# A change to a kernel

A Trainium2 kernel in Tile for eight cores. Each change is traced through the code before it is run; then its result is given, and at the end why.

## The inputs

From the reference program:

~~~python
kernel_name = 'mk_cond_resid_d2_seqx_r4_b4075b'
~~~

The reference program's inputs, by name, type and shape, before any split over the cores:

~~~text
x: bfloat16 [64, 64, 256]
cond_1024: bfloat16 [64, 256]
L0_cond_weight: bfloat16 [512, 512]
L0_cond_bias: bfloat16 [512]
L1_cond_gate_w: bfloat16 [768, 4]
L1_cond_gate_b: bfloat16 [4]
L1_cond_time_w: bfloat16 [256, 8]
L1_cond_time_b: bfloat16 [8]
L1_cond_ew1: bfloat16 [4, 256, 1024]
L1_cond_eb1: bfloat16 [4, 1024]
L1_cond_ew2: bfloat16 [4, 1024, 256]
L1_cond_eb2: bfloat16 [4, 256]
L1_cond_sw1: bfloat16 [256, 1024]
L1_cond_sb1: bfloat16 [1024]
L1_cond_sw2: bfloat16 [1024, 256]
L1_cond_sb2: bfloat16 [256]
~~~

## The kernel

This version passes the check below. Lines that stand in the diff are not repeated here, as marked.

~~~python
import numpy as np
from contextlib import ExitStack
import concourse.bass as bass
from concourse import mybir
from concourse.libnrt import PhysicalAddress
from concourse.replica_groups import get_dma_mask_from_physical, logical_to_physical_core_id
BF = mybir.dt.bfloat16
F32 = mybir.dt.float32
ALU = mybir.AluOpType
ACT = mybir.ActivationFunctionType
ENG = mybir.EngineType
AX = mybir.AxisListType
TB = 8
T = 64
# ... lines 15 to 26 stand in the diff
def kernel(tc, ins, outs):
    nc = tc.nc
    out = outs[0]
    ng = len(GROUPS)
    with ExitStack() as es:
        cp = es.enter_context(tc.sbuf_pool(name="const", bufs=1))
        wk = es.enter_context(tc.sbuf_pool(name="work", bufs=2))
        x = ins["x"]
# ... lines 35 to 60 stand in the diff
        nc.sync.dma_start(out=rows[0:32, :], in_=ins["L1_cond_eb1"][:, :].rearrange("e (c p) -> (e c) p", p=128))
        nc.sync.dma_start(out=rows[32:40, :], in_=ins["L1_cond_sb1"][:].rearrange("(c p) -> c p", p=128))
        nc.sync.dma_start(out=rows[40:48, :], in_=ins["L1_cond_eb2"][:, :].rearrange("e (c p) -> (e c) p", p=128))
        nc.sync.dma_start(out=rows[48:50, :], in_=ins["L1_cond_sb2"][:].rearrange("(c p) -> c p", p=128))
        w1 = [cp.tile([128, 2, 1024], BF, name=f"w1_{e}") for e in range(5)]
        w2 = [cp.tile([128, 8, U], BF, name=f"w2_{e}") for e in range(5)]
        for e in (4, 0, 1, 3, 2):
            a, b = (ins["L1_cond_sw1"][:, :], ins["L1_cond_sw2"][:, :]) if e == 4 else (ins["L1_cond_ew1"][e, :, :], ins["L1_cond_ew2"][e, :, :])
# ... lines 69 to 74 stand in the diff
        nc.gpsimd.dma_start(out=tw[:], in_=ins["L1_cond_time_w"][:, :].rearrange("(k p) e -> p k e", p=128))
# ... lines 76 to 220 stand in the diff
        def mod_act():
            nc.scalar.activation(out=th[:], in_=hflat, func=ACT.Tanh, scale=0.5)
# ... lines 223 to 247 stand in the diff
                clock[0] = t
                par = t % 2
                for k in range(2):
                    rhs = H0[:, k, :] if t == 0 else hist[:, t - 1, k * TB:(k + 1) * TB, 3]
                    for q in range(2):
                        for j in range(2):
                            col = j * 256 + q * 128
                            nc.tensor.matmul(R[j][q][:, t, :], lhsT=w0[:, 2 + k, col:col + 128], rhs=rhs,
                                             start=False, stop=True, skip_group_check=True)
                for q in range(2):
                    nc.scalar.activation(out=D0[q][par][:, :, 2], in_=R[0][q][:, t, :], func=ACT.Tanh, scale=0.5)
                    nc.scalar.activation(out=D1[par][:, q * TB:(q + 1) * TB, 0:4:3].rearrange("p i j -> p j i"),
                                         in_=R[1][q][:, t, None, :].to_broadcast([128, 2, TB]), func=ACT.Tanh)
                for q in range(2):
                    nc.vector.tensor_tensor_scan(out=hist[:, t, q * TB:(q + 1) * TB, :].rearrange("p i j -> p (i j)"),
                                                 data0=D0[q][par][:].rearrange("p i j -> p (i j)"),
                                                 data1=D1[par][:, q * TB:(q + 1) * TB, :].rearrange("p i j -> p (i j)"),
                                                 initial=0.0, op0=ALU.mult, op1=ALU.add)
# ... lines 266 to 343 stand in the diff
                for lo, hi in regions[e]:
                    lo, hi = max(lo, b * 128), min(hi, b * 128 + 128)
                    if lo < hi:
                        nt = (hi - lo) // TB
                        v = lambda a: a[:, :, lo:hi].rearrange("p k (t b) -> p k t b", b=TB)
                        nc.vector.tensor_tensor(out=v(prod[e]), in0=v(ysb[e]), in1=wv[:, e, None, None, :].to_broadcast([128, 2, nt, TB]), op=ALU.mult)
        def combine(b):
            po = ps.tile([128, U], F32, name="l2")
            terms = [base] + prod
            for k in range(2):
                for i, a in enumerate(terms):
# ... lines 355 to 383 stand in the diff
                route = {}
                root = PhysicalAddress.from_phys(logical_to_physical_core_id(arm.logical - rank))
                if rank:
                    mask = get_dma_mask_from_physical(arm.pa.phys, root.phys)
                    engines = [i for i in range(16) if mask >> i & 1]
                    for b in range(4):
                        moves = []
                        for j, i in enumerate(engines):
                            moves.append(bass.RemoteDMATransfer(
                                pieces=[([bass.Src(mine[b][8 * t:8 * t + 8, :])],
                                         [bass.Dst(rx[b][8 * rank:8 * rank + 8, t, :], rid=arm.pa.rid, pnc=root.pnc, write_sem=cc.sems[b].sem)])
                                        for t in range(j, 16, len(engines))], dma_engine_mask=1 << i))
                        cc.remote_dma_fused(moves)
                else:
                    cc.wait_entry_barrier(synchronizes=[r[:] for r in rx])
                    n = sum(get_dma_mask_from_physical(logical_to_physical_core_id(arm.logical + r), root.phys).bit_count() for r in range(1, 8))
# ... lines 400 to 406 stand in the diff
~~~

## The check

Each version is built for the chip and then run in the instruction-level simulator with its race detector on. The run must end, and the outputs must be finite and agree with the reference within bounds. A version can fail by a data race, a semaphore race, a deadlock, NaN or inf, wrong values, a read of memory that it has not written, or a refusal by the build. The simulator fills memory that was never written with NaN and refuses most reads of bytes that still belong to an earlier tile. Tile gives a tile its slot at its first write; tiles of one tag take their slots in the order in which the code first writes them, while other ready work may be reordered; a deadlock over slots is found when the kernel is built. The race detector takes semaphore waits and drains, with what follows from them, as order. Queue order serves between TensorE's matmuls and transposes, except in the row-tile case below; on another engine it does not order a compute instruction's write after an earlier compute instruction's read, whatever the distance. It also counts as data races, when nothing orders them, two engines on one PSUM bank and 32-partition quadrant, reads included; two matmuls from different row tiles of one tiling mode into one bank and quadrant; and two Pool instructions in which different Q7 cores both read or both write the same 16 partitions, the cores being counted from each operand's start partition. A wait on an engine's compute instruction covers its earlier compute instructions. Most reads of SBUF or PSUM bytes last written under another tensor's name are refused, padding included.

## Change 1, to the kernel above

~~~diff
--- before.py
+++ after.py
@@ -15,12 +15,14 @@
 U = 256
 E = 4
 HEAD = 21
-GROUPS = [(0, 11), (11, 21), (21, 32), (32, 42), (42, 49), (49, 56), (56, 64)]
-WINDOW = 560.0
+GROUPS = [(t, t + 8) for t in range(0, 64, 8)]
+N = 64
+WINDOW = 585.0
+MM = 27.5
 def live(g):
     t0, t1 = GROUPS[g]
-    region = 0 if t1 <= HEAD else 1 if t1 <= 2 * HEAD else 2
-    return [[0, 1, 3], [0, 2, 3], [0, 1, 2, 3]][region], region
+    drop = (2,) if t1 <= HEAD else (1,) if t0 >= HEAD and t1 <= 2 * HEAD else ()
+    return [e for e in (0, 1, 3, 2) if e not in drop]
 def input_shard_spec():
     ax = ("core_a", "core_b", "hbm")
     return {"x": (ax, None, None), "cond_1024": (ax, None)}
@@ -35,26 +37,33 @@
         xtok = cp.tile([128, 4, U], BF, name="xtok")
         w0 = cp.tile([128, 4, 512], BF, name="w0")
         w0d = ins["L0_cond_weight"][:, :].rearrange("(k p) n -> p k n", p=128)
-        h0 = cp.tile([128, U], BF, name="h0")
-        brow = cp.tile([128, 512], BF, name="brow")
+        h0 = cp.tile([TB, U], BF, name="h0")
+        brow = cp.tile([2, 512], BF, name="brow")
         rows = cp.tile([128, 128], BF, name="rows")
         def load_x(g, eng):
             eng.dma_start(out=xtok[:, g, :], in_=x[:, 16 * g:16 * g + 16, :].rearrange("b t u -> t b u"))
         nc.sync.dma_start(out=w0[:, 2:4, :], in_=w0d[:, 2:4, :])
-        load_x(0, nc.scalar)
-        nc.sync.dma_start(out=w0[:, 0:2, :], in_=w0d[:, 0:2, :])
-        nc.vector.memset(h0[:], 0.0)
-        nc.scalar.dma_start(out=h0[0:TB, :], in_=ins["cond_1024"][:, :])
-        nc.vector.memset(brow[:], 0.0)
+        nc.scalar.dma_start(out=w0[:, 0:2, :], in_=w0d[:, 0:2, :])
+        load_x(0, nc.sync)
+        nc.scalar.dma_start(out=h0[:], in_=ins["cond_1024"][:, :])
         nc.vector.memset(brow[0:1, 0:256], 1.0)
+        nc.vector.memset(brow[0:1, 256:512], 0.0)
         nc.scalar.dma_start(out=brow[1:2, :], in_=ins["L0_cond_bias"][None, :])
         nc.scalar.preload_act_table_set("gelu_apprx_tanh_and_others")
         ident = cp.tile([128, 128], BF, name="ident")
+        warm = cp.tile([128, 512], BF, name="warm")
+        nc.gpsimd.memset(warm[:], 0.0)
         nc.gpsimd.memset(ident[:], 1.0)
         nc.gpsimd.affine_select(out=ident[:], in_=ident[:], compare_op=ALU.is_equal, fill=0.0, base=0,
                                 pattern=[[-1, 128]], channel_multiplier=1)
-        ones = cp.tile([128, 384], BF, name="ones")
+        ones = cp.tile([2, 128], BF, name="ones")
         nc.gpsimd.memset(ones[:], 1.0)
+        D0 = [[cp.tile([128, 8, 4], F32, name=f"d0_{q}{i}") for i in range(2)] for q in range(2)]
+        for q in range(2):
+            for i in range(2):
+                nc.gpsimd.memset(D0[q][i][:, :, 0], 0.0)
+                nc.gpsimd.memset(D0[q][i][:, :, 1], -1.0)
+                nc.gpsimd.memset(D0[q][i][:, :, 3], 1.0)
         for g in range(1, 4):
             load_x(g, nc.sync)
         nc.vector.memset(rows[:], 0.0)
@@ -69,6 +78,8 @@
             nc.sync.dma_start(out=w1[e][:], in_=a.rearrange("(k p) n -> p k n", p=128))
             nc.sync.dma_start(out=w2[e][:], in_=b.rearrange("(k p) n -> p k n", p=128))
         rx = [cp.tile([64, 16, U], BF, name=f"rx{b}") for b in range(4)]
+        for b in range(4):
+            nc.sync.dma_start(out=rx[b][:], in_=warm[0:64, None, 0:U].to_broadcast([64, 16, U]))
         gw = cp.tile([128, 6, E], BF, name="gw")
         nc.gpsimd.dma_start(out=gw[:], in_=ins["L1_cond_gate_w"][:, :].rearrange("(a p) e -> p a e", p=128))
         tw = cp.tile([128, 2, 8], BF, name="tw")
@@ -76,145 +87,157 @@
         gb = cp.tile([128, 12], BF, name="gb")
         nc.gpsimd.dma_start(out=gb[:, 0:4], in_=ins["L1_cond_gate_b"][None, :].broadcast_to([128, 4]))
         nc.gpsimd.dma_start(out=gb[:, 4:12], in_=ins["L1_cond_time_b"][None, :].broadcast_to([128, 8]))
-        xT = cp.tile([128, 2, T * TB], BF, name="xT")
+        GT = cp.tile([128, 4, 2, E], BF, name="GT")
+        gs = cp.tile([128, 6, E], F32, name="gs")
+        nc.gpsimd.tensor_scalar(out=gs[:, 0:2, :], in0=gw[:, 0:2, :], scalar1=1.0 / 64, scalar2=None, op0=ALU.mult)
+        nc.gpsimd.tensor_scalar(out=gs[:, 2:6, :], in0=gw[:, 2:6, :], scalar1=1.0 / 43, scalar2=None, op0=ALU.mult)
+        nc.gpsimd.tensor_tensor(out=GT[:, 0], in0=gs[:, 0:2, :], in1=gs[:, 2:4, :], op=ALU.add)
+        nc.gpsimd.tensor_tensor(out=GT[:, 1], in0=gs[:, 0:2, :], in1=gs[:, 4:6, :], op=ALU.add)
+        nc.gpsimd.tensor_tensor(out=gs[:, 0:2, :], in0=gs[:, 0:2, :], in1=gs[:, 2:4, :], op=ALU.add)
+        nc.gpsimd.tensor_tensor(out=GT[:, 2], in0=gs[:, 0:2, :], in1=gs[:, 4:6, :], op=ALU.add)
+        nc.gpsimd.tensor_scalar(out=GT[:, 3], in0=GT[:, 2], scalar1=0.5, scalar2=None, op0=ALU.mult)
+        xT = cp.tile([128, T, 2, TB], BF, name="xT")
         hT0 = cp.tile([128, 2, TB], BF, name="hT0")
+        H0 = cp.tile([128, 2, TB], BF, name="H0")
         eb2T = cp.tile([128, 10], F32, name="eb2T")
-        D0 = [[cp.tile([128, 8, 4], F32, name=f"d0_{q}{i}") for i in range(2)] for q in range(2)]
         D1 = [cp.tile([128, 16, 4], F32, name=f"d1_{i}") for i in range(2)]
         hist = cp.tile([128, T, 16, 4], BF, name="hist")
-        x1T = [cp.tile([128, 2, (t1 - t0) * TB], BF, name=f"x1T{g}") for g, (t0, t1) in enumerate(GROUPS)]
+        x1T = cp.tile([128, T, 2, TB], BF, name="x1T")
         base = cp.tile([128, 2, T * TB], BF, name="base")
         ysb = [cp.tile([128, 2, T * TB], BF, name=f"y{e}") for e in range(E)]
         prod = [cp.tile([128, 2, T * TB], BF, name=f"pr{e}") for e in range(E)]
-        Sg = [cp.tile([128, 16], F32, name=f"S{r}") for r in range(3)]
         mine = [cp.tile([128, U], BF, name=f"mine{b}") for b in range(4)]
-        for q in range(2):
-            for i in range(2):
-                nc.gpsimd.memset(D0[q][i][:, :, 0], 0.0)
-                nc.gpsimd.memset(D0[q][i][:, :, 1], -1.0)
-                nc.gpsimd.memset(D0[q][i][:, :, 3], 1.0)
+        S = cp.tile([128, 5, 16], BF, name="S")
         nc.gpsimd.memset(prod[2][:, :, 0:HEAD * TB], 0.0)
         nc.gpsimd.memset(prod[1][:, :, HEAD * TB:2 * HEAD * TB], 0.0)
-        for b in range(4):
-            nc.gpsimd.memset(rx[b][:], 0.0)
         pR = es.enter_context(tc.psum_pool(name="pR", bufs=1))
         ps = es.enter_context(tc.psum_pool(name="ps", bufs=2))
         R = [[pR.tile([128, T, TB], F32, name=f"R{j}{q}") for q in range(2)] for j in range(2)]
-        def xpose(g):
+        act_q, dve_q, pe_q = [], [], []
+        clock = [0]
+        held = {"l1": 0, "l2": 0}
+        def xpose(g, cut):
             p = ps.tile([128, 2, 128], BF, name="l2")
+            held["l2"] += 1
             for k in range(2):
                 nc.tensor.transpose(p[:, k, :], xtok[:, g, k * 128:(k + 1) * 128], ident[:])
-            nc.vector.tensor_copy(xT[:, :, g * 128:(g + 1) * 128], p[:])
-        p = ps.tile([128, 2, 128], BF, name="l1")
-        for k in range(2):
-            nc.tensor.transpose(p[:, k, :], h0[:, k * 128:(k + 1) * 128], ident[:])
-        nc.vector.tensor_copy(hT0[:], p[:, :, 0:TB])
-        H0 = cp.tile([128, 2, TB], BF, name="H0")
-        nc.vector.tensor_scalar(out=H0[:], in0=hT0[:], scalar1=2.0, scalar2=None, op0=ALU.mult)
-        hflat = hT0[:].rearrange("p k b -> p (k b)")
-        nc.vector.tensor_copy(D1[0][:, :, 1:3], hflat[:, :, None].to_broadcast([128, 16, 2]))
-        nc.vector.tensor_scalar(out=w0[:, 2:4, :], in0=w0[:, 2:4, :], scalar1=0.5, scalar2=None, op0=ALU.mult)
-        xpose(0)
+            def copy(c0, c1):
+                nc.vector.tensor_copy(xT[:, 16 * g + c0 // TB:16 * g + c1 // TB, :, :].rearrange("p t k b -> p k t b"), p[:, :, c0:c1].rearrange("p k (t b) -> p k t b", b=TB))
+                if c1 == 128:
+                    held["l2"] -= 1
+            for c0, c1 in zip((0,) + cut, cut + (128,)):
+                dve_q.append((200.0, lambda c0=c0, c1=c1: copy(c0, c1)))
         def pre(j, q, t0, t1, first):
             o = R[j][q][:, t0:t1, :]
             col = slice(j * 256 + q * 128, j * 256 + q * 128 + 128)
-            for i, (lhsT, rhs) in enumerate(((w0[:, 0, col], xT[:, 0, t0 * TB:t1 * TB]), (w0[:, 1, col], xT[:, 1, t0 * TB:t1 * TB]),
+            res = []
+            for i, (lhsT, rhs) in enumerate(((w0[:, 0, col], xT[:, t0:t1, 0, :]), (w0[:, 1, col], xT[:, t0:t1, 1, :]),
                                              (brow[:, col], ones[:, 0:(t1 - t0) * TB]))):
-                nc.tensor.matmul(o, lhsT=lhsT, rhs=rhs, start=first and i == 0, stop=False, skip_group_check=True)
-        for q in range(2):
-            for j in range(2):
-                pre(j, q, 0, 16, True)
-        act_q, dve_q, pe_q = [], [], []
-        clock = [0]
-        held = {"l1": 0, "l2": 0}
+                res.append(((t1 - t0) * TB / 2.4 + 3, always,
+                            lambda i=i, lhsT=lhsT, rhs=rhs: nc.tensor.matmul(o, lhsT=lhsT, rhs=rhs, start=first and i == 0, stop=False, skip_group_check=True)))
+            return res
+        always = lambda: True
+        free = lambda slot: lambda: held[slot] < 2
+        wp = ps.tile([128, 512], F32, name="l1")
+        def keep_warm(n):
+            for _ in range(n):
+                nc.tensor.matmul(wp[:], lhsT=warm[:, 0:128], rhs=warm[:], start=True, stop=True)
+        with tc.manual_schedule(engines={ENG.PE, ENG.DVE}):
+            keep_warm(8)
+            nc.vector.tensor_scalar(out=w0[:, 2:4, :], in0=w0[:, 2:4, :], scalar1=0.5, scalar2=None, op0=ALU.mult)
+            xpose(0, (32,))
+            p = ps.tile([128, 2, TB], BF, name="l2")
+            for k in range(2):
+                nc.tensor.transpose(p[:, k, :], h0[:, k * 128:(k + 1) * 128], ident[0:TB, 0:TB])
+            dve_q.pop(0)[1]()
+            nc.vector.tensor_scalar(out=H0[:], in0=p[:], scalar1=2.0, scalar2=None, op0=ALU.mult)
+            nc.vector.tensor_copy(D1[0][:, :, 1:3], p[:].rearrange("p k b -> p (k b)")[:, :, None].to_broadcast([128, 16, 2]))
+            dve_q.append((80.0, lambda: nc.vector.tensor_copy(hT0[:], p[:])))
+            hflat = hT0[:].rearrange("p k b -> p (k b)")
+            for q in range(2):
+                for j in range(2):
+                    for _, _, go in pre(j, q, 0, 4, True):
+                        go()
         def ffn(g):
             t0, t1 = GROUPS[g]
-            n = (t1 - t0) * TB
-            cpb = 8 if n <= 64 else 4
-            mm = max(27.0, n / 2.4 + 1)
+            s = slice(t0 * TB, t1 * TB)
             hs, p1, p2, done = {}, {}, {}, {}
-            def l1(e, c0, c1):
+            def bias(e, h):
                 def go():
-                    if c0 == 0:
-                        hs[e] = wk.tile([128, 8, 128], BF, name="hs", bufs=3)
-                        done[e] = []
-                    if c0 % cpb == 0:
+                    if h == 0:
                         held["l1"] += 1
-                        p1[e] = ps.tile([128, cpb, n], F32, name="l1")
-                        r0 = e * 8 + c0
-                        nc.tensor.matmul(p1[e][:], lhsT=rows[:], rhs=ident[:, r0:r0 + cpb, None].to_broadcast([128, cpb, n]),
-                                         start=True, stop=False, skip_group_check=True)
-                    pt = p1[e]
-                    for c in range(c0, c1):
-                        for k in range(2):
-                            nc.tensor.matmul(pt[:, c % cpb, :], lhsT=w1[e][:, k, c * 128:c * 128 + 128], rhs=x1T[g][:, k, :],
-                                             start=False, stop=(k == 1), skip_group_check=True)
-                    if c1 % cpb == 0:
-                        b0 = c1 - cpb
+                        hs[e] = wk.tile([128, 8, N], BF, name="hs", bufs=4)
+                        p1[e] = ps.tile([128, 8, N], F32, name="l1")
+                    r0 = e * 8 + 2 * h
+                    nc.tensor.matmul(p1[e][:, 2 * h:2 * h + 2, :], lhsT=rows[:], rhs=ident[:, r0:r0 + 2, None].to_broadcast([128, 2, N]),
+                                     start=(h == 0), stop=False, skip_group_check=True)
+                return (57.0, free("l1") if h == 0 else always, go)
+            def l1(e, c, k):
+                def go():
+                    nc.tensor.matmul(p1[e][:, c, :], lhsT=w1[e][:, k, c * 128:c * 128 + 128], rhs=x1T[:, t0:t1, k, :],
+                                     start=False, stop=(k == 1), skip_group_check=True)
+                    if c == 7 and k == 1:
                         def gelu():
                             held["l1"] -= 1
-                            nc.scalar.activation(out=hs[e][:, b0:b0 + cpb, 0:n], in_=pt[:], func=ACT.Gelu_apprx_tanh)
-                            done[e].append(clock[0])
-                        act_q.append((cpb * n * 0.84 + 55, gelu))
-                return (8 * mm + (cpb * n / 2.4 if c0 % cpb == 0 else 0), lambda: c0 % cpb != 0 or held["l1"] < 2, go)
-            def l2(e, m):
+                            nc.scalar.activation(out=hs[e][:], in_=p1[e][:], func=ACT.Gelu_apprx_tanh)
+                            done[e] = clock[0]
+                        act_q.append((480.0, gelu))
+                return (MM, always, go)
+            def l2(e, m, c):
                 def ready():
-                    return len(done.get(e, ())) == 8 // cpb and done[e][-1] < clock[0] and (m == 1 or held["l2"] < 2)
+                    return c > 0 or (done.get(e, 99999) < clock[0] and (m == 1 or held["l2"] < 2))
                 def go():
-                    if m == 0:
+                    if m == 0 and c == 0:
                         held["l2"] += 1
-                        p2[e] = ps.tile([128, 2, n], F32, name="l2")
+                        p2[e] = ps.tile([128, 2, N], F32, name="l2")
                     pt = p2[e]
-                    for c in range(8):
-                        nc.tensor.matmul(pt[:, m, :], lhsT=w2[e][:, c, m * 128:m * 128 + 128], rhs=hs[e][:, c, 0:n], start=(c == 0), stop=(c == 7))
-                    if m == 1:
+                    nc.tensor.matmul(pt[:, m, :], lhsT=w2[e][:, c, m * 128:m * 128 + 128], rhs=hs[e][:, c, :], start=(c == 0), stop=(c == 7))
+                    if m == 1 and c == 7:
                         def evac():
                             held["l2"] -= 1
-                            s = slice(t0 * TB, t1 * TB)
-                            for k in range(2):
-                                if e == 4:
-                                    nc.vector.scalar_tensor_tensor(out=base[:, k, s], in0=pt[:, k, :], scalar=eb2T[:, 8 + k:9 + k], in1=x1T[g][:, k, :],
+                            todo[t0 // 16] -= 1
+                            if e == 4:
+                                for k in range(2):
+                                    nc.vector.scalar_tensor_tensor(out=base[:, k, s].rearrange("p (t b) -> p t b", b=TB), in0=pt[:, k, :].rearrange("p (t b) -> p t b", b=TB), scalar=eb2T[:, 8 + k:9 + k], in1=x1T[:, t0:t1, k, :],
                                                                    op0=ALU.add, op1=ALU.add)
-                                else:
-                                    nc.vector.tensor_scalar(out=ysb[e][:, k, s], in0=pt[:, k, :], scalar1=eb2T[:, 2 * e + k:2 * e + k + 1], scalar2=None,
-                                                            op0=ALU.add)
-                        dve_q.append(evac)
-                return (8 * mm, ready, go)
-            order = [4] + live(g)[0]
+                            else:
+                                nc.vector.tensor_tensor(out=ysb[e][:, :, s], in0=pt[:], in1=eb2T[:, 2 * e:2 * e + 2, None].to_broadcast([128, 2, N]), op=ALU.add)
+                        dve_q.append((260.0 if e == 4 else 200.0, evac))
+                return (MM, ready, go)
+            order = [4] + live(g)
             res = []
             for i in range(len(order) + 1):
                 if i < len(order):
-                    res += [l1(order[i], 0, 4), l1(order[i], 4, 8)]
+                    res += [bias(order[i], h) for h in range(4)]
+                    res += [l1(order[i], c, k) for c in range(8) for k in range(2)]
                 if i > 0:
-                    res += [l2(order[i - 1], 0), l2(order[i - 1], 1)]
+                    res += [l2(order[i - 1], m, c) for m in range(2) for c in range(8)]
             return res
+        todo = [2 + len(live(2 * b)) + len(live(2 * b + 1)) for b in range(4)]
         def run_pe(budget):
-            while pe_q and budget > 0 and pe_q[0][1]():
+            while pe_q and budget > 0.6 * pe_q[0][0] and pe_q[0][1]():
                 cost, _, go = pe_q.pop(0)
                 go()
                 budget -= cost
             return budget
-        def run_act(n_ready, budget):
-            while act_q and n_ready > 0 and budget > 0:
-                cost, go = act_q.pop(0)
+        def run_q(q, n_ready, budget):
+            while q and n_ready > 0 and budget > 0:
+                if q[0][0] > budget + 60:
+                    break
+                cost, go = q.pop(0)
                 go()
                 n_ready -= 1
                 budget -= cost
         def x1_of(g):
-            t0, t1 = GROUPS[g]
-            for k in range(2):
-                nc.vector.scalar_tensor_tensor(out=x1T[g][:, k, :].rearrange("p (t b) -> p t b", b=TB),
-                                               in0=hist[:, t0:t1, k * TB:(k + 1) * TB, 3], scalar=0.5,
-                                               in1=xT[:, k, t0 * TB:t1 * TB].rearrange("p (t b) -> p t b", b=TB),
-                                               op0=ALU.mult, op1=ALU.add)
-        seen = set()
-        def sums(g):
-            r = live(g)[1]
-            dst = Sg[r] if r not in seen else wk.tile([128, 16], F32, name="sg")
-            nc.vector.reduce_sum(dst[:].rearrange("p (k b) -> p k b", b=TB), x1T[g][:].rearrange("p k (t b) -> p k b t", b=TB), axis=AX.X)
-            if r in seen:
-                nc.vector.tensor_tensor(out=Sg[r][:], in0=Sg[r][:], in1=dst[:], op=ALU.add)
-            seen.add(r)
+            s = slice(8 * g, 8 * g + 8)
+            nc.vector.scalar_tensor_tensor(out=x1T[:, s].rearrange("p t k b -> p (t k b)"), in0=hist[:, s, :, 3].rearrange("p t j -> p (t j)"), scalar=0.5,
+                                           in1=xT[:, s].rearrange("p t k b -> p (t k b)"), op0=ALU.mult, op1=ALU.add)
+        def region_sum(i, a, t0, t1):
+            with nc.allow_low_precision(reason="fp32 sums, rounded once as matmul operands"):
+                nc.vector.reduce_sum(S[:, i, :], a[:, t0:t1].rearrange("p t k b -> p (k b) t"), axis=AX.X)
+        def last_sum():
+            with nc.allow_low_precision(reason="fp32 sums, rounded once as matmul operands"):
+                nc.vector.reduce_sum(S[:, 4, :], hist[:, 56:62, :, 3].rearrange("p t j -> p j t"), axis=AX.X)
         smod = cp.tile([128, 8, TB], F32, name="smod")
         silu = cp.tile([128, 2, TB], BF, name="silu")
         th = cp.tile([128, 16], F32, name="th")
@@ -223,25 +246,50 @@
         def mod_dve():
             nc.vector.tensor_scalar(out=th[:], in0=th[:], scalar1=0.5, scalar2=0.5, op0=ALU.mult, op1=ALU.add)
             nc.vector.tensor_tensor(out=silu[:].rearrange("p k b -> p (k b)"), in0=th[:], in1=hflat, op=ALU.mult)
-        def mod_pe():
+        pm = []
+        def mod_pe(j):
+            if j == 0:
+                held["l2"] += 1
+                pm.append(ps.tile([128, 8, TB], F32, name="l2"))
+            for k in range(2):
+                nc.tensor.matmul(pm[0][:, j, :], lhsT=tw[:, k, j:j + 1].to_broadcast([128, 128]), rhs=silu[:, k, :], start=(k == 0), stop=(k == 1))
+            if j == 7:
+                def fin():
+                    held["l2"] -= 1
+                    nc.vector.tensor_tensor(out=smod[:], in0=pm[0][:], in1=gb[:, 4:12, None].to_broadcast([128, 8, TB]), op=ALU.add)
+                g2 = cp.tile([128, 4, TB], F32, name="g2")
+                dve_q.append((140.0, fin))
+                dve_q.append((80.0, lambda: nc.vector.tensor_scalar(out=smod[:, 0:4, :], in0=smod[:, 0:4, :], scalar1=1.0, scalar2=None, op0=ALU.add)))
+                dve_q.append((200.0, lambda: nc.vector.tensor_tensor(out=g2[:], in0=smod[:, 0:4, :], in1=gb[:, 0:4, None].to_broadcast([128, 4, TB]), op=ALU.mult)))
+                dve_q.append((200.0, lambda: nc.vector.tensor_tensor(out=smod[:, 4:8, :], in0=smod[:, 4:8, :], in1=g2[:], op=ALU.add)))
+        def rows_pe():
             held["l2"] += 1
-            pm = ps.tile([128, 8, TB], F32, name="l2")
-            for j in range(8):
-                for k in range(2):
-                    nc.tensor.matmul(pm[:, j, :], lhsT=tw[:, k, j:j + 1].to_broadcast([128, 128]), rhs=silu[:, k, :], start=(k == 0), stop=(k == 1))
+            pr = ps.tile([128, 128], BF, name="l2")
+            nc.tensor.transpose(pr[:], rows[:], ident[:])
             def fin():
                 held["l2"] -= 1
-                nc.vector.tensor_tensor(out=smod[:], in0=pm[:], in1=gb[:, 4:12, None].to_broadcast([128, 8, TB]), op=ALU.add)
-                nc.vector.tensor_scalar(out=smod[:, 0:4, :], in0=smod[:, 0:4, :], scalar1=1.0, scalar2=None, op0=ALU.add)
-                g2 = cp.tile([128, 4, TB], F32, name="g2")
-                nc.vector.tensor_tensor(out=g2[:], in0=smod[:, 0:4, :], in1=gb[:, 0:4, None].to_broadcast([128, 4, TB]), op=ALU.mult)
-                nc.vector.tensor_tensor(out=smod[:, 4:8, :], in0=smod[:, 4:8, :], in1=g2[:], op=ALU.add)
-            dve_q.append(fin)
-        def rows_pe():
-            pr = ps.tile([128, 128], BF, name="l2")
-            nc.tensor.transpose(pr[:], rows[:], ident[:])
-            dve_q.append(lambda: nc.vector.tensor_copy(eb2T[:], pr[:, 40:50]))
-        always = lambda: True
+                nc.vector.tensor_copy(eb2T[:], pr[:, 40:50])
+            dve_q.append((75.0, fin))
+        pz = []
+        def gate_mm(r, e, k, rhs, first=False, last=False):
+            if not pz:
+                held["l2"] += 1
+                pz.append(ps.tile([128, E, TB], F32, name="l2"))
+            nc.tensor.matmul(pz[0][:, e, :], lhsT=GT[:, r, k, e:e + 1].to_broadcast([128, 128]), rhs=rhs,
+                             start=first, stop=last, skip_group_check=True)
+        def gate_early():
+            res = []
+            for e in range(E):
+                for i, r in enumerate((0, 1, 2, 2, 3)):
+                    for k in range(2):
+                        first = e == 0 and i == 0 and k == 0
+                        res.append((MM, free("l2") if first else always,
+                                    lambda r=r, e=e, k=k, i=i, first=first: gate_mm(r, e, k, S[:, i, k * TB:(k + 1) * TB], first=first)))
+            return res
+        def gate_late(t):
+            for e in range(E):
+                for k in range(2):
+                    gate_mm(3, e, k, hist[:, t, k * TB:(k + 1) * TB, 3], last=(t == T - 1 and k == 1))
         gend = {t1: g for g, (t0, t1) in enumerate(GROUPS)}
         with tc.manual_schedule(engines={ENG.PE, ENG.Activation, ENG.DVE}):
             for t in range(T):
@@ -266,78 +314,72 @@
                 if t + 1 < T:
                     nc.vector.tensor_scalar(out=D1[1 - par][:, :, 1:3], in0=hist[:, t, :, 3:4].to_broadcast([128, 16, 2]), scalar1=0.5, scalar2=None,
                                             op0=ALU.mult)
+                if t == 0:
+                    for q in range(2):
+                        for j in range(2):
+                            pe_q += pre(j, q, 4, 16, False)
+                    for g in range(1, 4):
+                        pe_q.append((110.0, free("l2"), lambda g=g: xpose(g, ())))
+                        if g == 1:
+                            pe_q.append((27.0, lambda: clock[0] >= 4, lambda: None))
+                        for q in range(2):
+                            for j in range(2):
+                                pe_q += pre(j, q, 16 * g, 16 * g + 16, False)
+                if t == 1:
+                    act_q.append((100, mod_act))
+                if t == 2:
+                    dve_q.append((150.0, mod_dve))
+                if t == 4:
+                    pe_q[0:0] = [(2 * MM, free("l2") if j == 0 else always, lambda j=j: mod_pe(j)) for j in range(8)]
+                if t == 6:
+                    pe_q.append((56.0, free("l2"), rows_pe))
+                for i, at, a, t0, t1 in ((0, 24, x1T, 0, 21), (1, 48, x1T, 21, 42), (3, 50, xT, 56, 64), (2, 57, x1T, 42, 56)):
+                    if t == at:
+                        dve_q.append((61.0 + 16 * (t1 - t0), lambda i=i, a=a, t0=t0, t1=t1: region_sum(i, a, t0, t1)))
+                if t == 61:
+                    dve_q.insert(0, (160.0, last_sum))
                 na, nd = len(act_q), len(dve_q)
-                if 1 <= t <= 3:
-                    pe_q.append((300.0, always, lambda g=t: xpose(g)))
-                if 6 <= t <= 9:
-                    pe_q.append((480.0, always, lambda j=t % 2, q=(t - 6) // 2: pre(j, q, 16, 64, False)))
-                if t == 2:
-                    act_q.append((100, mod_act))
-                if t == 3:
-                    dve_q.append(mod_dve)
-                if t == 5:
-                    pe_q.append((430.0, always, mod_pe))
-                    pe_q.append((110.0, always, rows_pe))
-                run_pe(WINDOW)
-                run_act(na, 300)
-                for _ in range(nd):
-                    dve_q.pop(0)()
+                if t == 62:
+                    pe_q[0:0] = gate_early()
+                if t == 63:
+                    pe_q.insert(0, (8 * MM, always, lambda: gate_late(62)))
+                left = run_pe(WINDOW)
+                if t < 8 and left > 200:
+                    keep_warm(1)
+                run_q(act_q, na, 500.0)
+                run_q(dve_q, nd, 540.0)
                 if t + 1 in gend:
                     g = gend[t + 1]
-                    x1_of(g)
-                    dve_q.append(lambda g=g: sums(g))
+                    dve_q.insert(0, (200.0, lambda g=g: x1_of(g)))
                     pe_q += ffn(g)
-        print("left over PE ns", sum(i[0] for i in pe_q))
+        print("left over PE ns", sum(i[0] for i in pe_q), len(dve_q), len(act_q))
         wv = cp.tile([128, E, TB], BF, name="wv")
-        def gate_pe():
-            ga = cp.tile([128, 3, 16], BF, name="ga")
-            c0 = cp.tile([128, 16], F32, name="c0")
-            nc.vector.tensor_tensor(out=c0[:], in0=Sg[0][:], in1=Sg[1][:], op=ALU.add)
-            nc.vector.tensor_scalar(out=c0[:], in0=c0[:], scalar1=1.0 / 64, scalar2=None, op0=ALU.mult)
-            nc.vector.scalar_tensor_tensor(out=ga[:, 0, :], in0=Sg[2][:], scalar=1.0 / 64, in1=c0[:], op0=ALU.mult, op1=ALU.add)
-            for r in range(2):
-                cr = cp.tile([128, 16], F32, name=f"cr{r}")
-                nc.vector.tensor_tensor(out=cr[:], in0=Sg[2][:], in1=Sg[r][:], op=ALU.add)
-                nc.vector.tensor_scalar(out=ga[:, 1 + r, :], in0=cr[:], scalar1=1.0 / 43, scalar2=None, op0=ALU.mult)
-            pz = ps.tile([128, E, TB], F32, name="l2")
-            for e in range(E):
-                for i in range(6):
-                    r, k = divmod(i, 2)
-                    nc.tensor.matmul(pz[:, e, :], lhsT=gw[:, i, e:e + 1].to_broadcast([128, 128]), rhs=ga[:, r, k * TB:(k + 1) * TB],
-                                     start=(i == 0), stop=(i == 5))
-            return pz
-        def gate_rest(pz):
+        def gate_ops():
             V = nc.vector
-            z = cp.tile([128, E, TB], F32, name="z")
-            V.tensor_tensor(out=z[:], in0=pz[:], in1=smod[:, 0:4, :], op=ALU.mult)
-            V.tensor_tensor(out=z[:], in0=z[:], in1=smod[:, 4:8, :], op=ALU.add)
-            m = cp.tile([128, TB], F32, name="m")
-            V.reduce_max(m[:], z[:].rearrange("p e b -> p b e"), axis=AX.X)
-            d = cp.tile([128, E, TB], F32, name="d")
-            V.tensor_tensor(out=d[:], in0=z[:], in1=m[:, None, :].to_broadcast([128, E, TB]), op=ALU.subtract)
-            q = cp.tile([128, E, TB], F32, name="q")
-            nc.scalar.activation(out=q[:], in_=d[:], func=ACT.Tanh, scale=0.5)
-            rank = cp.tile([128, E, TB], F32, name="rank")
-            gt = cp.tile([128, E, E, TB], F32, name="gt")
+            til = lambda n, sh: cp.tile(sh, F32, name=n)
+            z, d, q, den, pr = (til(n, [128, E, TB]) for n in ("z", "d", "q", "den", "pr"))
+            m, s2, rank, gt, both = til("m", [128, TB]), til("s2", [128, TB]), til("rank", [128, E, TB]), til("gt", [128, E, E, TB]), til("both", [128, 2 * E, TB])
+            cmp = []
             for e in range(E):
                 if e > 0:
-                    V.tensor_tensor(out=gt[:, e, 0:e, :], in0=z[:, 0:e, :], in1=z[:, e:e + 1, :].to_broadcast([128, e, TB]), op=ALU.is_ge)
-                V.tensor_tensor(out=gt[:, e, e:E, :], in0=z[:, e:E, :], in1=z[:, e:e + 1, :].to_broadcast([128, E - e, TB]), op=ALU.is_gt)
-            V.reduce_sum(rank[:], gt[:].rearrange("p e j b -> p e b j"), axis=AX.X)
-            den = cp.tile([128, E, TB], F32, name="den")
-            V.tensor_scalar(out=den[:], in0=q[:], scalar1=-1.0, scalar2=1.0, op0=ALU.mult, op1=ALU.add)
-            V.reciprocal(den[:], den[:])
-            pr = cp.tile([128, E, TB], F32, name="pr")
-            V.scalar_tensor_tensor(out=pr[:], in0=q[:], scalar=1.0, in1=den[:], op0=ALU.add, op1=ALU.mult)
-            tot = cp.tile([128, TB], F32, name="tot")
-            V.reduce_sum(tot[:], pr[:].rearrange("p e b -> p b e"), axis=AX.X)
-            ws = cp.tile([128, E, TB], F32, name="ws")
-            V.scalar_tensor_tensor(out=ws[:], in0=rank[:], scalar=1.5, in1=pr[:], op0=ALU.is_lt, op1=ALU.mult)
-            s2 = cp.tile([128, TB], F32, name="s2")
-            V.reduce_sum(s2[:], ws[:].rearrange("p e b -> p b e"), axis=AX.X)
-            V.scalar_tensor_tensor(out=s2[:], in0=tot[:], scalar=1e-8, in1=s2[:], op0=ALU.mult, op1=ALU.add)
-            V.reciprocal(s2[:], s2[:])
-            V.tensor_tensor(out=wv[:], in0=ws[:], in1=s2[:, None, :].to_broadcast([128, E, TB]), op=ALU.mult)
+                    cmp.append(lambda e=e: V.tensor_tensor(out=gt[:, e, 0:e, :], in0=z[:, 0:e, :], in1=z[:, e:e + 1, :].to_broadcast([128, e, TB]), op=ALU.is_ge))
+                cmp.append(lambda e=e: V.tensor_tensor(out=gt[:, e, e:E, :], in0=z[:, e:E, :], in1=z[:, e:e + 1, :].to_broadcast([128, E - e, TB]), op=ALU.is_gt))
+            return [
+                lambda: V.tensor_tensor(out=z[:], in0=pz[0][:], in1=smod[:, 0:4, :], op=ALU.mult),
+                lambda: V.tensor_tensor(out=z[:], in0=z[:], in1=smod[:, 4:8, :], op=ALU.add),
+                lambda: V.reduce_max(m[:], z[:].rearrange("p e b -> p b e"), axis=AX.X),
+                cmp[0],
+                lambda: V.tensor_tensor(out=d[:], in0=z[:], in1=m[:, None, :].to_broadcast([128, E, TB]), op=ALU.subtract),
+                lambda: nc.scalar.activation(out=q[:], in_=d[:], func=ACT.Tanh, scale=0.5),
+            ] + cmp[1:] + [
+                lambda: V.tensor_scalar(out=den[:], in0=q[:], scalar1=-1.0, scalar2=1.0, op0=ALU.mult, op1=ALU.add),
+                lambda: V.reduce_sum(rank[:], gt[:].rearrange("p e j b -> p e b j"), axis=AX.X),
+                lambda: V.scalar_tensor_tensor(out=pr[:], in0=q[:], scalar=1.0, in1=den[:], op0=ALU.add, op1=ALU.divide),
+                lambda: V.scalar_tensor_tensor(out=both[:, 0:E, :], in0=rank[:], scalar=1.5, in1=pr[:], op0=ALU.is_lt, op1=ALU.mult),
+                lambda: V.tensor_scalar(out=both[:, E:2 * E, :], in0=pr[:], scalar1=1e-8, scalar2=None, op0=ALU.mult),
+                lambda: V.reduce_sum(s2[:], both[:].rearrange("p e b -> p b e"), axis=AX.X),
+                lambda: V.tensor_tensor(out=wv[:], in0=both[:, 0:E, :], in1=s2[:, None, :].to_broadcast([128, E, TB]), op=ALU.divide),
+            ]
         regions = {0: [(0, 512)], 1: [(0, 168), (336, 512)], 2: [(168, 512)], 3: [(0, 512)]}
         def products(b):
             for e in range(E):
@@ -355,29 +397,34 @@
                     lhsT = a[:, k, b * 128:(b + 1) * 128]
                     nc.tensor.matmul(po[:, k * 128:(k + 1) * 128], lhsT=lhsT, rhs=ident[:], start=(i == 0), stop=(i == len(terms) - 1))
             nc.scalar.copy(mine[b][:], po[:])
-        with tc.manual_schedule(engines={ENG.PE}):
-            def drain(n):
-                for _ in range(n):
-                    if not pe_q:
-                        break
-                    clock[0] += 1
-                    if pe_q[0][1]():
-                        pe_q.pop(0)[2]()
-                    while act_q:
-                        act_q.pop(0)[1]()
-                    while dve_q:
-                        dve_q.pop(0)()
-            drain(max(0, len(pe_q) - 17))
-            with tc.high_priority():
-                pz = gate_pe()
-                gate_rest(pz)
-            drain(len(pe_q) - 4)
-            for b in range(3):
-                products(b)
-                combine(b)
-            drain(99)
-            products(3)
-            combine(3)
+        with tc.manual_schedule(engines={ENG.PE, ENG.Activation, ENG.DVE}):
+            gate_late(T - 1)
+            if dve_q:
+                dve_q.pop(0)[1]()
+            ops = gate_ops()
+            nxt, step, done_at = 0, 0, None
+            while nxt < 4:
+                clock[0] += 1
+                step += 1
+                na, nd = len(act_q), len(dve_q)
+                if done_at is not None and step > done_at:
+                    if todo[nxt] == 0:
+                        combine(nxt)
+                        nxt += 1
+                run_pe(600.0)
+                for _ in range((2, 3, 5, 5, 3, 3)[step - 1] if step <= 6 else 99):
+                    if ops:
+                        ops.pop(0)()
+                if not ops and done_at is None:
+                    products(0)
+                    done_at, ready = step, 1
+                elif done_at is not None and ready < 4 and todo[ready] == 0 and ready <= nxt:
+                    products(ready)
+                    ready += 1
+                for _ in range(na):
+                    act_q.pop(0)[1]()
+                for _ in range(min(nd, 1 if ops else 3)):
+                    dve_q.pop(0)[1]()
         with tc.collective(replica_groups=[list(range(8))], shared_outs=[r[:] for r in rx], sems=4) as cc:
             for arm in tc.SwitchCoreId([ENG.Pool], n=128):
                 rank = arm.logical % 8
@@ -400,7 +447,6 @@
                     for b in range(4):
                         cc.wait_inc(cc.sems[b], n, acquire=[rx[b][:]])
         for b in range(4):
-            eng = [nc.sync, nc.scalar][b % 2]
             ts = slice(16 * b, 16 * b + 16)
-            eng.dma_start(out=out[0:8, ts, :].rearrange("b t u -> t b u"), in_=mine[b][:])
-            eng.dma_start(out=out[8:64, ts, :], in_=rx[b][8:64, :, :])
+            nc.sync.dma_start(out=out[0:8, ts, :].rearrange("b t u -> t b u"), in_=mine[b][:])
+            nc.sync.dma_start(out=out[8:64, ts, :], in_=rx[b][8:64, :, :])
~~~

### Trace

1. The diff in order.
   - GROUPS becomes eight groups of 8 steps, N=64; `live` returns a list.
   - `h0` shrinks to [8,256], `brow` to [2,512], `ones` to [2,128]; new `warm`. The loads of w0 and x are reordered.
   - `rx` is filled by DMA from `warm`. `GT` and `gs` are built on Pool. `xT` and `x1T` take the layout [128, 64, 2, 8]; `S` replaces `Sg`.
   - `xpose(g, cut)` now queues its copies on `dve_q`. `pre` returns a list of queue items.
   - `wp` takes tag l1, `keep_warm` writes it, and a manual prologue follows.
   - `ffn` is cut into single matmuls. `run_q` replaces `run_act` and the DVE loop. `x1_of`, `region_sum`, `last_sum`, `mod_pe`, `rows_pe` and the gate matmuls are queued.
   - The t loop, the gate chain, the tail loop and the output DMAs are rewritten.

2. PSUM space. R is four tiles of 64*8*4 = 2048 B, so four banks. Tags l1 and l2 with bufs=2 make four more. `wp` is 512 fp32, one bank; l1's [128,8,64] F32 is also one bank. Eight banks in total, which fits.

3. Small operands. `brow[0:1, 0:256]` and `[0:1, 256:512]` are memset and row 1 comes by DMA, so both partitions are written. `ones` is [2,128]; the widest slice is 16*8 = 128. The h0 transpose reads [8,128] with `ident[0:TB, 0:TB]` and writes [128,8] BF, with even runs. Nothing missing here.

4. `rx` is filled from `warm[0:64, None, 0:U]`, memset earlier on Pool under that name. A DMA source may repeat, as the Trainium skill's page "DMA: Bandwidth & Descriptors" says. Closed.

5. GT. Pool instructions read `gw`, loaded above, and write `gs` and `GT`, all in SBUF. `GT[:, 3]` is half of `GT[:, 2]`, matching hist's factor of 0.5 in x1. The in-place sum, with the sum into `GT[:, 2]` after it, gives region 2 its 1/64+1/43+1/43. The algebra agrees.

6. Prologue. `dve_q` is empty when `xpose(0, (32,))` runs. `zip((0,) + cut, cut + (128,))` gives (0,32) and (32,128), so two copies are queued. `dve_q.pop(0)[1]()` issues only (0,32), which writes xT[0:4]. The hT0 copy is then appended. `pre(j, q, 0, 4, True)` reads xT[0:4], which is written. Left queued: the copy of (32,128), which writes xT[4:16], and the hT0 copy.

7. Question: is that second copy issued before anything reads xT[4:16]? Trip t=0:
   - The R matmuls, tanhs and scans run and the D1 update follows. None of these printed lines touches `dve_q`.
   - `pe_q += pre(j, q, 4, 16, False)` adds 12 items of 96/2.4+3 = 43 ns, each with condition `always`.
   - `left = run_pe(WINDOW)` comes before `run_q(dve_q, nd, 540.0)`. The budget is 585 and all twelve cost 516, so all twelve are issued here.
   - Their rhs is `xT[:, t0:t1, 0, :]` and `xT[:, t0:t1, 1, :]` with t0=4, t1=16. No write of those bytes has been issued at that point; only xT[0:4] has one.
   - `run_q` issues `copy(32,128)` after them.

8. Could dependency tracking turn this round? Dependencies follow the order in which instructions are issued in the code. The matmul comes first, so the later copy becomes a write after a read and is made to wait for the matmul. PE also keeps its written order under `manual_schedule`. So eight of the twelve matmuls (two per q and j) read SBUF bytes never written, on every schedule. The simulator holds NaN there. The sums would land in R at steps 4 to 15 and reach tanh and the scan at t=4.

9. Does the pattern repeat? For g=1 the entry `lambda: clock[0] >= 4` holds back the matmuls until the copy has gone. For g=2 and 3 there is no such entry.
   - t=4: eight `mod_pe` items cost 440, leaving 145; the gate and two matmuls of 56.3 follow.
   - t=5: the ten others leave 22, too little for `xpose(2)`, which needs more than 66.
   - t=6: `xpose(2)` queues its copy, then eight `pre` matmuls of g=2 are issued at once. `nd` was taken before `run_pe`, so the copy goes out at t=7 at the earliest. xT[32:48] is read unwritten too. Group 3 does the same at t=7.

10. x1T for FFN group 0. `x1_of(0)` is queued at the end of t=7 and `run_q` issues it at t=8. At t=8, PE still has eight `pre` items (450) and `rows_pe`, with budget left for a single bias, so the l1 matmuls start at t=9. This place holds, through backlog alone.

11. l2 slots at t=0. After the twelve matmuls 69 ns remain, above 0.6*110 = 66, and `held["l2"]` is 1, so `xpose(1)` is issued. Its tile takes the slot of `xpose(0)`, released by the copy (32,128) that DVE issues later in t=0. That copy waits only for PE work ahead of `xpose(1)`. No cycle. `wp` is last written at t=7 at the latest, before any FFN l1 tile.

12. Sums. At t=24 `x1_of(2)` sits first in `dve_q`, ahead of the sum over 0:21. At t=57 `x1_of(6)` has gone at t=56. `last_sum` is inserted before `nd` is counted at t=61, and `gate_early` follows at t=62. These orders hold. The two `reduce_sum` calls with BF output stand under `allow_low_precision`.

13. Tail. `pz` is read by `gate_ops` after `gate_late(T - 1)`, which PE issues first. Output DMAs read `mine` and `rx` as earlier. Nothing found that would come sooner than step 7.

14. Weighing. Step 7 is certain and comes first, in the first trip; step 9 repeats it later. No refusal by the build and no slot cycle was found ahead of it. The forecast is a read of never-written xT[4:16] by the `pre(…, 4, 16, …)` matmuls. NaN is the consequence of that read, so the alternative label is NaN on the way.

Verdict before the run: it reads memory that it has not written, or goes out of bounds (chance of passing: 4 in 100).

### Result

The version read memory that it had not written, or went out of bounds.

~~~text
concourse.bass_interp.WorkerFailure: Worker process crashed during simulation: 1 (exit code 1), 2 (exit code 1), 3 (exit code 1), 4 (exit code 1), 5 (exit code 1), 6 (exit code 1), 7 (exit code 1), 8 (exit code 1)
Worker 1 raised RuntimeError: Attempt to read data for sbuf tensor xT_188 (id: 37) accessed memory that's uninitialized
(The other workers' errors are in this exception's `raised`, and on stderr.)
~~~

## Trying a fix

Steps 7 and 9 found this fault: the message's `xT_188` is `xT`, read before `copy(32,128)` and again for groups 2 and 3. `pre` must wait for its copy. The tail slips likewise: `combine(3)` precedes `products(3)` when `todo[3]` reaches 0 at a step's end.

~~~diff
--- before.py
+++ after.py
@@ -116,4 +116,5 @@
         act_q, dve_q, pe_q = [], [], []
         clock = [0]
+        xdone = [0]
         held = {"l1": 0, "l2": 0}
         def xpose(g, cut):
@@ -124,4 +125,5 @@
             def copy(c0, c1):
                 nc.vector.tensor_copy(xT[:, 16 * g + c0 // TB:16 * g + c1 // TB, :, :].rearrange("p t k b -> p k t b"), p[:, :, c0:c1].rearrange("p k (t b) -> p k t b", b=TB))
+                xdone[0] = 16 * g + c1 // TB
                 if c1 == 128:
                     held["l2"] -= 1
@@ -134,5 +136,5 @@
             for i, (lhsT, rhs) in enumerate(((w0[:, 0, col], xT[:, t0:t1, 0, :]), (w0[:, 1, col], xT[:, t0:t1, 1, :]),
                                              (brow[:, col], ones[:, 0:(t1 - t0) * TB]))):
-                res.append(((t1 - t0) * TB / 2.4 + 3, always,
+                res.append(((t1 - t0) * TB / 2.4 + 3, lambda: xdone[0] >= t1,
                             lambda i=i, lhsT=lhsT, rhs=rhs: nc.tensor.matmul(o, lhsT=lhsT, rhs=rhs, start=first and i == 0, stop=False, skip_group_check=True)))
             return res
@@ -409,5 +411,5 @@
                 na, nd = len(act_q), len(dve_q)
                 if done_at is not None and step > done_at:
-                    if todo[nxt] == 0:
+                    if todo[nxt] == 0 and nxt < ready:
                         combine(nxt)
                         nxt += 1
~~~

Each queued `pre` now follows its copy: steps 4 to 15 go out at t=1, before t=4 needs them, and groups 2 and 3 end by t=12. FFN starts about three steps later, which keeps `x1_of` ahead of its readers. `nxt < ready` puts every `products` before its `combine`. The risk is a shifted queue near t=62, where `gate_early` needs an l2 slot, or another fault hidden so far in the rewritten tail. Chance of passing: 77 in 100.

The patched version stopped with an error in the simulator.

~~~text
concourse.bass_interp.WorkerFailure: Worker process crashed during simulation: 1 (exit code 1), 2 (exit code 1), 3 (exit code 1), 4 (exit code 1), 5 (exit code 1), 6 (exit code 1), 7 (exit code 1), 8 (exit code 1)
Worker 1 raised NotImplementedError: DVE TensorScalarPtr wait:S[DVE_88]>=266 out=[dt.float32@pr_2404_set:[[32, 128], [1, 32]]] in=[dt.float32@q_2402_set:[[32, 128], [1, 32]], 1, dt.float32@den_2403_set:[[32, 128], [1, 32]]] op0=AluOpType.add reverse0=False op1=AluOpType.divide reverse1=False apply_transpose=False is_tensor_scalar_addr=False is_scalar_tensor_tensor=True is_tensor_tensor_scan=False negate_second_output=False  update:S[DVE_88]++1 layer=timed_kernel: divide has no VectorE implementation on trn2 (neuron-cc rejects it); use GpSimd
(The other workers' errors are in this exception's `raised`, and on stderr.)
~~~

### A second try, on top of the first

The run shows that the first fault is gone: the t loop was simulated as far as the gate chain, where another fault that it hid now shows. The message names a VectorE instruction with output `pr`, inputs `q` and `den`, `op0` add and `op1` divide, and says that divide has no VectorE implementation on trn2. That is the `V.scalar_tensor_tensor` for `pr` in `gate_ops`. Change 1 set it off by folding the former `V.reciprocal(den[:], den[:])` into `op1=ALU.divide`. The `wv` instruction, with `in1` from `s2` and `op=ALU.divide`, has the same slip and would stop next. A repair has to supply both quotients from supported operations: a reciprocal in place and a multiply, as the kernel had before. Moving the work to GpSimd would break up the chain written for VectorE.

~~~diff
--- before.py
+++ after.py
@@ -376,10 +376,12 @@
             ] + cmp[1:] + [
                 lambda: V.tensor_scalar(out=den[:], in0=q[:], scalar1=-1.0, scalar2=1.0, op0=ALU.mult, op1=ALU.add),
+                lambda: V.reciprocal(den[:], den[:]),
                 lambda: V.reduce_sum(rank[:], gt[:].rearrange("p e j b -> p e b j"), axis=AX.X),
-                lambda: V.scalar_tensor_tensor(out=pr[:], in0=q[:], scalar=1.0, in1=den[:], op0=ALU.add, op1=ALU.divide),
+                lambda: V.scalar_tensor_tensor(out=pr[:], in0=q[:], scalar=1.0, in1=den[:], op0=ALU.add, op1=ALU.mult),
                 lambda: V.scalar_tensor_tensor(out=both[:, 0:E, :], in0=rank[:], scalar=1.5, in1=pr[:], op0=ALU.is_lt, op1=ALU.mult),
                 lambda: V.tensor_scalar(out=both[:, E:2 * E, :], in0=pr[:], scalar1=1e-8, scalar2=None, op0=ALU.mult),
                 lambda: V.reduce_sum(s2[:], both[:].rearrange("p e b -> p b e"), axis=AX.X),
-                lambda: V.tensor_tensor(out=wv[:], in0=both[:, 0:E, :], in1=s2[:, None, :].to_broadcast([128, E, TB]), op=ALU.divide),
+                lambda: V.reciprocal(s2[:], s2[:]),
+                lambda: V.tensor_tensor(out=wv[:], in0=both[:, 0:E, :], in1=s2[:, None, :].to_broadcast([128, E, TB]), op=ALU.mult),
             ]
         regions = {0: [(0, 512)], 1: [(0, 168), (336, 512)], 2: [(168, 512)], 3: [(0, 512)]}
~~~

Both divides become a reciprocal and a multiply, which the kernel before change 1 used on the same values. `gate_ops` grows from 19 to 21 entries, and the counts 2, 3, 5, 5, 3, 3 sum to 21, so the chain still ends at step 6. The values should differ only by rounding. What remains at risk is the code after the gate chain, the combines and the output, which the simulator had not yet finished. Chance of passing: 86 in 100.

The patched version passed the check.

The run confirms the combined patch in the simulator; the patched version was not run on a chip. It cures both faults. No run tested `nxt < ready` alone, so that hunk is not proven. By the queue costs, the first `l1` matmuls move from t=9 to about t=12. For groups 0 to 6 the `l1` items still follow their `x1_of` only through the items ahead of them in `pe_q`; a ready condition there would secure it. For group 7 the `dve_q.pop(0)[1]()` before the tail loop issues `x1_of(7)` first.

## Why change 1 failed

Tile takes dependencies from the order in which the code issues instructions, so a read issued before any write of its bytes has nothing to wait for. The kernel before the change issued the copy inside `xpose`, ahead of `pre`. A chip would be harmed too: by the code the matmuls would use stale SBUF bytes (not run).

For the second fault the rule is that an ALU operation has to exist on the engine that is given it. The earlier chain stayed within that by a reciprocal and a multiply.

The trace in hindsight. The forecast was right, by the right cause. Step 7 decided it, with step 6 supplying the copy left in the queue.

The result settles that the build accepts the kernel and that xT is the tensor. Step 9's reads of xT[32:48] and of group 3 were not reached (not run); the patched version lacks them, because the `xdone` condition gates every queued `pre`.

Step 13 passed over two things in the tail. One is the pair of `ALU.divide` operations in `gate_ops`, which the first try's run exposed. The other is that `combine` tests `todo[nxt]` before `products` of that block has been issued. No run reached that order by itself, but it can be followed in the printed loop.

To carry over. When a copy is moved from inline code into a queue, follow the trips by hand and check that the copy is taken from its queue before any of its readers is issued, or that the readers' ready condition tests for it.
